# A change to a kernel

A Trainium2 kernel in raw Bass. Each change is traced through the code before it is run; then its result is given, and at the end why.

## The inputs

From the reference program:

~~~python
kernel_name = 'mk_gps_d1_gnn_r8_bff6d9'
~~~

The reference program's inputs, by name, type and shape:

~~~text
x: float32 [384, 1024]
src: int32 [12288]
dst: int32 [12288]
edge_type_5: int32 [12288]
L0_gnn_edge_type_weights: float32 [4]
L0_gnn_wq: float32 [1024, 1024]
L0_gnn_bq: float32 [1024]
L0_gnn_wk: float32 [1024, 1024]
L0_gnn_bk: float32 [1024]
L0_gnn_wv: float32 [1024, 1024]
L0_gnn_bv: float32 [1024]
L0_gnn_wiq: float32 [1024, 1024]
L0_gnn_biq: float32 [1024]
L0_gnn_wik: float32 [1024, 1024]
L0_gnn_bik: float32 [1024]
L0_gnn_wiv: float32 [1024, 1024]
L0_gnn_biv: float32 [1024]
L0_gnn_wo: float32 [1024, 1024]
L0_gnn_bo: float32 [1024]
L0_mix_Wq: float32 [1024, 1024]
L0_mix_bq: float32 [1024]
L0_mix_Wk: float32 [1024, 1024]
L0_mix_bk: float32 [1024]
L0_mix_Wv: float32 [1024, 1024]
L0_mix_bv: float32 [1024]
L0_mix_Wo: float32 [1024, 1024]
L0_mix_bo: float32 [1024]
L0_ffn_base_W: float32 [1024, 1024]
L0_ffn_base_b: float32 [1024]
L0_ffn_disc_mu: float32 [8, 1024]
L0_ffn_disc_sigma: float32 [8, 1024]
L0_ffn_down_W: float32 [8, 1024, 64]
L0_ffn_down_b: float32 [8, 64]
L0_ffn_up_W: float32 [8, 64, 1024]
L0_ffn_up_b: float32 [8, 1024]
L0_ffn_conv_W: float32 [8, 1024, 1024]
L0_ffn_conv_b: float32 [8, 1024]
~~~

## The kernel

This version passes the check below. Parts that the changes do not touch are left out, as marked.

~~~python
from contextlib import ExitStack
import concourse.bass as bass
from concourse import mybir
F32 = mybir.dt.float32
F32R = mybir.dt.float32r
I32 = mybir.dt.int32
U32 = mybir.dt.uint32
ALU = mybir.AluOpType
ACT = mybir.ActivationFunctionType
X = mybir.AxisListType.X
ds = bass.ds
P = 128
N = 384
D = 1024
NT = N // P
KB = D // P
HD = 64
HALF = 512
E = 12288
CH = E // P
CJ = 3
STEPS = CH // CJ
STREAMS = 4
DEEP = CH // STREAMS
QUARTERS = (1, 2, 3, 0)
DEAD = 262144.0
EXPERTS = 8
R = 64
EPS = 1e-5
SCALE = 1.0 / HD ** 0.5
ABSENT = -1e30
SLOTS = 3
WARM = 21
FILL = 4
FIRST = 32
QUAD = 32
NQ = P // QUAD
JOBS = 40
SPARE = 4
A_SLOTS = (0, 1, 2, SLOTS + SPARE - 1)
A_USES = [(A_SLOTS[a % 4], a // 4) for a in range(FIRST)]
A_BANKS = (0, 1, 6, 7)
DEPTH = len(A_SLOTS) - 1
def slot_use(r):
    return r % SLOTS, FIRST // 4 + r // SLOTS
V2_JOBS = ((0, 1, 2, 3), (5, 6, 7, 8))
K2_FIRST = 4
def pair_jobs(j):
    first = 9 + 4 * j
    if j == KB - 1:
        return None, first + 1, first, first + 2
    return first, first + 1, first + 2, first + 3
TAIL = [slot_use(JOBS + b) for b in range(23)]
SPARE_FIRST = (0, 0, 0, FIRST // 4)
C_USES = TAIL[:16]
E_USES = [(SLOTS + n, SPARE_FIRST[n]) for n in range(SPARE)] + TAIL[16:20]
V_USES = [(SLOTS + n, SPARE_FIRST[n] + 1) for n in range(SPARE)] + TAIL[20:23] + [(SLOTS, 2)]
BIAS_ROW = 96
def score_bank(h, t):
    return 1 if h and t == NT - 1 else 2 + 3 * h + t
V2_BANKS = ((2, 3, 4), (5, 6, 7))
C_BANKS = ((3, 4, 6), (0, 5, 2))
E_BANKS = ((3, 2, 6), (0, 4, 5))
V_BANKS = (1, 7)
LN_BANKS = ((6, 4, 2), (6, 4, 0))
C_ID, C_TRI, C_ONES, C_EIDX, C_ONE, C_ALL = 0, 128, 256, 384, 392, 520
def gps_layer(nc, x, out, weights, conv, down, upT, up_b, down_b, conv_b, disc, bias_cols,
              rows, edge_weights, edge_rows, edge_cols, consts):
    with ExitStack() as ctx:
        def sb(name, shape, dt):
            return ctx.enter_context(nc.sbuf_tensor(name, shape, dt))
        def sem(name):
            return ctx.enter_context(nc.semaphore(name))
        key_dram = nc.dram_tensor("key_dram", [CH, P], F32, kind="Internal").ap()
        turn_dram = [nc.dram_tensor(f"turn{h}", [P, NT * N], F32, kind="Internal").ap() for h in range(2)]
        tables = [nc.dram_tensor(f"table{g}", [N * N, 1], F32, kind="Internal").ap() for g in range(STREAMS)]
# ... lines 77 to 82 left out
        T2 = [sb(f"T2_{c}", [P, KB, N], F32R) for c in ("hi", "lo")]
        Q2 = sb("Q2", [P, KB, N], F32)
        V2 = sb("V2", [P, KB, N], F32)
        mask = sb("mask", [P, NT, N], F32)
        U = sb("U", [P, 6 * D], F32)
# ... lines 88 to 94 left out
        sq_q = U[:, 2304:2688]
        sq_k = U[:, 2688:3072]
        mix_v = U[:, 3072:3456]
# ... lines 98 to 104 left out
        feat = [T2[c][:, KB - 1, :] for c in range(2)]
# ... lines 106 to 113 left out
        ew_t = sb("ew_t", [P, 8], F32)
        v2f = V2[:].rearrange("p k n -> p (k n)")
        erow_i = v2f[0:CH, 0:2 * P].bitcast(I32)
        erow = v2f[0:CH, 2 * P:4 * P]
        ecol_i = v2f[:, 4 * P:4 * P + 3 * CH].bitcast(I32)
        v2_rows = v2f.rearrange("p (t d) -> p t d", t=NT)
        ecol = v2f[:, 1536:1536 + 3 * CH]
        ekey = v2f[:, 1824:1824 + CH]
        evalue = sb("evalue", [P, CH], F32)
        typed = [evalue[:]] + [v2f[:, 1024 + c * CH:1024 + (c + 1) * CH] for c in range(4)]
        dup = v2f[:, 1920:1920 + CH]
        where = sb("where", [P, CH], I32)
        stats = sb("stats", [P, NT, 2, 6], F32)
# ... lines 127 to 133 left out
        PS = ctx.enter_context(nc.psum_tensor("PS", [P, 8, HALF], F32))
# ... lines 135 to 203 left out
        vh_ready = sem("vh_ready")
        vs_ready = sem("vs_ready")
# ... lines 206 to 222 left out
        o_summed = sem("o_summed")
        oh_ready = sem("oh_ready")
        ol_ready = sem("ol_ready")
        sq_done = sem("sq_done")
        sq_summed = sem("sq_summed")
        feat_exp = sem("feat_exp")
        feat_hi = sem("feat_hi")
        feat_ready = sem("feat_ready")
        coeff_done = sem("coeff_done")
        mixv_ready = sem("mixv_ready")
        mix_ready = sem("mix_ready")
        mh_ready = sem("mh_ready")
        ml_ready = sem("ml_ready")
# ... lines 236 to 274 left out
        def _(sp):
            def load_weights(slot, use, src):
                sp.wait_ge(lo_ready[slot], use + 1)
                sp.dma_start(raw[slot][:], src).then_inc(w_in[slot], 16)
# ... lines 279 to 283 left out
            load_weights(*A_USES[1], weights[1])
            sp.dma_start(cst[:, C_TRI:C_ALL], consts[:, C_TRI:C_ALL]).then_inc(cst_in, 16)
            sp.dma_start(erow_i, edge_rows).then_inc(edges_in, 16)
            sp.dma_start(ecol_i, edge_cols).then_inc(edges_in, 16)
            sp.dma_start(bias[:], bias_cols).then_inc(const_in, 16)
            sp.dma_start(disc_in[:], disc).then_inc(const_in, 16)
            load_weights(*A_USES[2], weights[2])
# ... lines 291 to 304 left out
            def blocks_out(j, h):
                sp.wait_ge(block_ready, j * 6 + 3 * h + 3)
                if j:
                    sp.wait_ge(turned_in[h], 64 * j)
                sp.dma_start(turn_dram[h], blocks).then_inc(block_out, 16)
            def turned_back(j, h):
                sp.wait_ge(block_out, 16 * (2 * j + h + 1))
                if h and j:
                    sp.wait_ge(pT_ready, 2 * j)
                for c in range(NQ):
                    sp.dma_start(landing[h][c * QUAD:(c + 1) * QUAD, :].rearrange("j (a y) -> j a y", a=NQ),
                                 turn_dram[h].rearrange("(a j) (c y) -> c j a y", a=NQ, c=NQ)[c]
                                 ).then_inc(turned_in[h], 16)
# ... lines 318 to 326 left out
                load_weights(*slot_use(n + 2), weights[34 + n])
                turned_back(j, 1)
                load_weights(*slot_use(n + 3), weights[35 + n])
            for b in range(5, 16):
                load_weights(*C_USES[b], weights[72 + b])
                if b == 5:
                    sp.wait_ge(vs_ready, KB)
                if b == 7:
                    sp.wait_ge(score_read, KB * 6 + 1)
                if 5 <= b < 9:
                    load_weights(*E_USES[(b - 5)], weights[72 + 16 + (b - 5)])
            for e in range(4, 8):
                load_weights(*E_USES[e], weights[72 + 16 + e])
# ... lines 340 to 357 left out
        def _(pool):
            def split_lo(slot, use):
                pool.wait_ge(hi_ready[slot], use + 1)
                pool.tensor_tensor(w_lo[slot][:], raw[slot][:], w_hi[slot][:].bitcast(F32),
                                   ALU.subtract).then_inc(lo_ready[slot], 1)
            pool.dma_start(ew[:], edge_weights.partition_broadcast(P)).then_inc(ew_in, 16)
            given = [(lo_ready[s], 1) for s in range(SLOTS + SPARE)] + [
# ... lines 365 to 387 left out
                if g == 0:
                    pool.wait_ge(lo_ready[A_SLOTS[3]], FIRST // 4 + 1)
                pool.dma_start(into, tables[g].rearrange("(t p n) o -> p t (n o)", t=NT, p=P)).then_inc(
                    table_in[g - 1] if g else first_mask_in, 16)
            def mix_lo(j):
                pool.wait_ge(mh_ready, j + 1)
                pool.tensor_tensor(T2[1][:, j, :], mix_v, T2[0][:, j, :].bitcast(F32),
                                   ALU.subtract).then_inc(ml_ready, 1)
            def out_lo(j):
                pool.wait_ge(oh_ready, j + 1)
                high, low = (T0[c][:, j, :].rearrange("p (t a i) -> p a t i", t=NT, a=NQ) for c in range(2))
                pool.tensor_tensor(low, attn_o.rearrange("p (a t i) -> p a t i", t=NT, a=NQ), high.bitcast(F32),
                                   ALU.subtract).then_inc(ol_ready, 1)
            def values(j):
                mine = v2_rows[:, :, j * P:(j + 1) * P].rearrange("p t (h d) -> p t h d", h=2)
                pool.wait_ge(v_copied, 2 * NT)
                if j:
                    pool.wait_ge(pv_done, 2 * j)
                pool.tensor_copy(vs[:, :, :, 0:HD], mine).then_inc(vh_ready, 1)
                pool.wait_ge(vh_ready, j + 1)
                pool.tensor_tensor(vs[:, :, :, HD:P], mine, vs[:, :, :, 0:HD].bitcast(F32),
                                   ALU.subtract).then_inc(vs_ready, 1)
            for j in range(KB):
                if j:
                    pool.wait_ge(vs_ready, j)
                    mix_lo(j - 1)
                    pool.wait_ge(ml_ready, j)
                values(j)
                if j:
                    pool.wait_ge(vs_ready, j + 1)
                    out_lo(j - 1)
                    pool.wait_ge(ol_ready, j)
                if j == KB - 1:
                    pool.wait_ge(ql_ready, KB)
                    pool.dma_start(row_bo, rows[0:2, :].partition_broadcast(P)).then_inc(rows_in, 16)
            mix_lo(KB - 1)
            pool.wait_ge(ml_ready, KB)
            pool.wait_ge(pT_ready, KB * 2 - 1)
            pool.wait_ge(block_ready, KB * 6)
            pool.wait_ge(feat_ready, KB)
            pool.dma_start(x_rows, x.rearrange("(t p) d -> p t d", p=P)).then_inc(xr_in, 16)
            out_lo(KB - 1)
            pool.wait_ge(ol_ready, KB)
            pool.wait_ge(w_used[C_USES[15][0]], C_USES[15][1] + 2)
            pool.memset(t0l[:, 0:2 * D].bitcast(F32), 0.0).then_inc(aug_zero, 1)
            pool.wait_ge(aug_zero, 1)
# ... lines 434 to 446 left out
        def _(act):
            def split_hi(slot, use):
                act.wait_ge(w_in[slot], use * 16 + 16)
                act.wait_ge(w_used[slot], use + 1)
                act.activation(w_hi[slot][:], raw[slot][:], ACT.Copy).then_inc(hi_ready[slot], 1)
            def guess_rstd(n):
                t = n % NT
                act.wait_ge(var_ready, t + 3)
                act.activation(rstd[:, 1, t:t + 1], rstd[:, 0, t:t + 1], ACT.Sqrt).then_inc(rstd_guess, 1)
            def norm_rows(which, done):
                guess_rstd(NT * which)
                guess_rstd(NT * which + 1)
                act.wait_ge(rstd_ready, 2)
                act.activation(xn_rows[:, 1, :], x_rows[:, 1, :], ACT.Identity, scale=rstd[:, 2, 1:2],
                               bias=rstd[:, 3, 1:2]).then_inc(done, 1)
                guess_rstd(NT * which + 2)
            def turned(t, which=0):
                b = LN_BANKS[which][t]
                return PS[:, b:b + 2, :].rearrange("p b (k n) -> p (b k) n", k=4), slice(t * P, (t + 1) * P)
            for t in range(NT):
                act.dma_start(x_rows[:, t, HALF:D], x[t * P:(t + 1) * P, HALF:D]).then_inc(x_in[t][1], 16)
            act.dma_start(cst[:, 0:C_TRI], consts[:, 0:C_TRI]).then_inc(id_in, 16)
            act.wait_ge(warm_ready, 1)
            act.activation(tiny[:, 24:25], w_lo[2][:, 0:1].bitcast(F32), ACT.Sqrt)
# ... lines 471 to 477 left out
            for t in range(NT):
                act.wait_ge(xt_turned, t + 1)
                banks, r = turned(t)
                ks = slice(0, 4 if t == 2 else KB)
                act.activation(xT[0][:, ks, r], banks[:, ks, :], ACT.Copy).then_inc(xt_hi, 1)
                if t == 0:
                    split_hi(*A_USES[0])
# ... lines 485 to 507 left out
            def v2_out(half):
                slot, use = slot_use(V2_JOBS[half][3])
                for t in range(NT):
                    if half and t < NT - 1:
                        act.wait_ge(v_tile, t + 1)
                    else:
                        act.wait_ge(w_used[slot], use + 2)
                    act.activation(v2_rows[:, t, half * HALF:(half + 1) * HALF], PS[:, V2_BANKS[half][t], :],
                                   ACT.Copy).then_inc(v_copied, 1)
            def k2_hi(j, r):
                slot, use = slot_use(r)
                act.wait_ge(w_used[slot], use + 2)
                act.activation(k_part[0], PS[:, 0, 0:N], ACT.Identity,
                               bias=bias[:, 4 * KB + j:4 * KB + j + 1]).then_inc(kh_ready, 1)
            def q2_hi(j):
                if j:
                    act.wait_ge(score_done, 6 * j)
                act.activation(q_part[0][:], Q2[:, j, :], ACT.Copy).then_inc(qh_ready, 1)
            for r in range(9):
                if r < 8:
# ... lines 528 to 537 left out
            def turned_hi(j, h):
                act.wait_ge(turned_in[h], 64 * (j + 1))
                act.wait_ge(pv_done, 2 * j + h)
                act.activation(probT[0][:].rearrange("p m (a x) -> p a m x", a=NQ),
                               landing[h].rearrange("p (a m x) -> p a m x", a=NQ, m=NT),
                               ACT.Copy).then_inc(pT_hi, 1)
            def pair(j):
                rk, rq, rm, rv = pair_jobs(j)
                last = j == KB - 1
                ahead = [slot_use(9 + 4 * j + n) for n in range(1, 5)]
                def exps(h):
                    act.wait_ge(nmax_ready, j * 2 + (h + 1))
                    for t in range(NT):
                        act.activation(prob[:, h, t, :], prob[:, h, t, :], ACT.Exp, bias=nmax[:, h, t:t + 1],
                                       scale=SCALE, accum_out=ssum[:, h, t:t + 1]).then_inc(exp_done, 1)
                def normalise(h):
                    act.wait_ge(recip_done, j * 2 + (h + 1))
                    for t in range(NT):
                        act.activation(prob[:, h, t, :], prob[:, h, t, :], ACT.Copy,
                                       scale=rsum[:, h, t:t + 1]).then_inc(prob_ready, 1)
                def square(dst, bank, n, r):
                    slot, use = slot_use(r)
                    act.wait_ge(w_used[slot], use + 2)
                    act.activation(dst, PS[:, bank, 0:N], ACT.Square,
                                   bias=bias[:, n * KB + j:n * KB + j + 1]).then_inc(sq_done, 1)
                split_hi(*ahead[0])
                split_hi(*ahead[1])
                if not last:
                    q2_hi(j + 1)
                exps(0)
                exps(1)
                if last:
                    split_hi(*ahead[2])
                else:
                    k2_hi(j + 1, rk)
                normalise(0)
                if j:
                    pv_copy(j - 1, 0)
                    turned_hi(j - 1, 1)
                normalise(1)
                if j:
                    mix_hi(j - 1)
                    act.wait_ge(feat_ready, j)
                square(sq_q, 1, 6, rq)
                if not last:
                    split_hi(*ahead[2])
                square(sq_k, 0, 7, rm)
                if j:
                    pv_copy(j - 1, 1)
                act.wait_ge(sq_summed, j + 1)
                act.activation(sq_q, sq_q, ACT.Exp, scale=-0.5).then_inc(feat_exp, 1)
                act.wait_ge(feat_exp, j + 1)
                act.activation(feat[0], sq_q, ACT.Copy).then_inc(feat_hi, 1)
                split_hi(*ahead[3])
                turned_hi(j, 0)
                if j:
                    out_hi(j - 1)
                mix_value(j, rv)
            def mix_value(j, rv):
                slot, use = slot_use(rv)
                act.wait_ge(w_used[slot], use + 2)
                if j:
                    act.wait_ge(ml_ready, j)
                act.activation(mix_v, PS[:, 1, 0:N], ACT.Identity,
                               bias=bias[:, 8 * KB + j:8 * KB + j + 1]).then_inc(mixv_ready, 1)
            def pv_copy(j, h):
                act.wait_ge(pv_done, j * 2 + (h + 1))
                if j and h == 0:
                    act.wait_ge(ol_ready, j)
                rows_in_psum = slice(64 * (1 - h), 64 * (1 - h) + 64)
                act.activation(attn_o[64 * h:64 * h + 64, :], PS[rows_in_psum, 7, 0:N],
                               ACT.Copy).then_inc(pv_copied, 1)
            def mix_hi(j):
                act.wait_ge(mix_ready, j + 2)
                act.activation(T2[0][:, j, :], mix_v, ACT.Copy).then_inc(mh_ready, 1)
            def out_hi(j):
                act.wait_ge(o_summed, j * 2 + 3)
                act.activation(T0[0][:, j, :].rearrange("p (t a i) -> p a t i", t=NT, a=NQ),
                               attn_o.rearrange("p (a t i) -> p a t i", t=NT, a=NQ), ACT.Copy).then_inc(oh_ready, 1)
            for j in range(KB):
                pair(j)
            mix_hi(KB - 1)
            split_hi(*C_USES[2])
            split_hi(*C_USES[3])
            pv_copy(KB - 1, 0)
            turned_hi(KB - 1, 1)
            split_hi(*C_USES[4])
            pv_copy(KB - 1, 1)
            out_hi(KB - 1)
            def x2_high(t):
                act.wait_ge(x2_turned, t + 1)
                banks, r = turned(t, 1)
                act.activation(xT[0][:, :, r], banks, ACT.Copy).then_inc(x2_hi, 1)
            def x2_copy(t):
                act.wait_ge(x2_done, t + 1)
                banks, r = turned(t, 1)
                act.activation(xn_T[:, :, r], banks, ACT.Copy).then_inc(x2_copied, 1)
            act.wait_ge(pv_done, 2 * KB)
            for b in range(5, 16):
# ... lines 637 to 664 left out
            act.wait_ge(hdown_done, 1)
            act.activation(h_low[0:R, :], PS[R:2 * R, 7, 0:N], ACT.Copy).then_inc(hlow_ready, 1)
            split_hi(*V_USES[5])
            act.wait_ge(h_step, 2)
            act.activation(hT[0][0:R, :], h_sum[0:R, :], ACT.Copy).then_inc(hT_hi, 1)
            split_hi(*V_USES[6])
            split_hi(*V_USES[7])
            for half in range(2):
                slot, use = V_USES[4 * half + 3]
                act.wait_ge(w_used[slot], use + 2)
                act.activation(pc[0][0:BIAS_ROW, half * HALF:(half + 1) * HALF], PS[0:BIAS_ROW, V_BANKS[half], :],
                               ACT.Copy).then_inc(pc_hi, 1)
        @block.vector
        def _(dve):
            normed = [0]
            def step(ins):
                normed[0] += 1
                ins.then_inc(norm_step, 1)
                dve.wait_ge(norm_step, normed[0])
            def half_stats(t, c):
                dve.bn_stats(stats[:, t, c, :], x_rows[:, t, c * HALF:(c + 1) * HALF]).then_inc(norm_step, 1)
                normed[0] += 1
            def row_stats(t):
                dve.wait_ge(norm_step, normed[0])
                step(dve.bn_aggr(mv[:, t, :], stats[:, t, :, :].rearrange("p c s -> p (c s)")))
                dve.tensor_scalar(rstd[:, 0, t:t + 1], mv[:, t, 1:2], EPS, None, ALU.add).then_inc(var_ready, 1)
# ... lines 691 to 703 left out
            def turned(t, which=0):
                b = LN_BANKS[which][t]
                return PS[:, b:b + 2, :].rearrange("p b (k n) -> p (b k) n", k=4), slice(t * P, (t + 1) * P)
            dve.memset(w_lo[2][:, 0:P + HALF].bitcast(F32), 0.0).then_inc(warm_ready, 1)
            def first_stats(t):
                for c in range(2):
                    dve.wait_ge(x_in[t][c], 16)
                    half_stats(t, c)
            def first_var(ts):
                dve.wait_ge(norm_step, normed[0])
                for t in ts:
                    dve.bn_aggr(mv[:, t, :], stats[:, t, :, :].rearrange("p c s -> p (c s)")).then_inc(norm_step, 1)
                normed[0] += len(ts)
                dve.wait_ge(norm_step, normed[0])
                c = slice(ts[0], ts[-1] + 1)
                dve.tensor_scalar(rstd[:, 0, c], mv[:, c, 1], EPS, None, ALU.add).then_inc(var_ready, 1)
            def first_roots(ts, guess):
                c = slice(ts[0], ts[-1] + 1)
                v, y, z = (rstd[:, n, c] for n in range(3))
                dve.wait_ge(rstd_guess, guess)
                step(dve.reciprocal(y, y))
                step(dve.tensor_tensor(z, y, v, ALU.mult))
                step(dve.scalar_tensor_tensor(out=z, in0=z, scalar=-0.5, in1=y, op0=ALU.mult, op1=ALU.mult))
                step(dve.scalar_tensor_tensor(out=z, in0=z, scalar=1.5, in1=y, op0=ALU.add, op1=ALU.mult))
# ... lines 728 to 739 left out
            def split_weights(slot, use):
                dve.wait_ge(hi_ready[slot], use + 1)
                dve.tensor_tensor(w_lo[slot][:], raw[slot][:], w_hi[slot][:].bitcast(F32),
                                  ALU.subtract).then_inc(lo_ready[slot], 1)
# ... lines 744 to 810 left out
            def default_diagonal():
                dve.wait_ge(first_mask_in, 16)
                dve.wait_ge(id_in, 16)
                for t in range(NT):
                    dve.scalar_tensor_tensor(out=bare[:, t, :], in0=mask[:, t, t * P:(t + 1) * P], scalar=ABSENT,
                                             in1=ident, op0=ALU.is_equal, op1=ALU.mult).then_inc(diag_step, 1)
                dve.wait_ge(diag_step, NT)
                for t in range(NT):
                    dve.copy_predicated(mask[:, t, t * P:(t + 1) * P], bare[:, t, :].bitcast(U32),
                                        ew[:, 3:4].broadcast_to([P, P])).then_inc(diag_step, 1)
                dve.wait_ge(diag_step, 2 * NT)
            def merge_table(g):
                dve.wait_ge(table_in[g], 16)
                dve.tensor_scalar(present, later[g], ABSENT, None, ALU.not_equal).then_inc(mask_step, 1)
                dve.wait_ge(mask_step, 2 * g + 1)
                dve.copy_predicated(mask[:].rearrange("p t n -> p (t n)"),
                                    present.bitcast(U32).rearrange("p t n -> p (t n)"),
                                    later[g].rearrange("p t n -> p (t n)")).then_inc(mask_step, 1)
                dve.wait_ge(mask_step, 2 * g + 2)
# ... lines 830 to 842 left out
            def k2_lo(j):
                dve.wait_ge(kh_ready, j + 1)
                dve.scalar_tensor_tensor(out=k_part[1], in0=PS[:, 0, 0:N],
                                         scalar=bias[:, 4 * KB + j:4 * KB + j + 1], in1=k_part[0].bitcast(F32),
                                         op0=ALU.add, op1=ALU.subtract).then_inc(kl_ready, 1)
            def q2_lo(j):
                dve.wait_ge(qh_ready, j + 1)
                dve.tensor_tensor(q_part[1][:], Q2[:, j, :], q_part[0][:].bitcast(F32),
                                  ALU.subtract).then_inc(ql_ready, 1)
# ... lines 852 to 862 left out
            def pv_sum(j, h):
                r = slice(64 * h, 64 * h + 64)
                dve.wait_ge(pv_copied, j * 2 + (h + 1))
                dve.scalar_tensor_tensor(out=attn_o[r, :], in0=PS[r, 7, 0:N],
                                         scalar=bias[r, 5 * KB + j:5 * KB + j + 1], in1=attn_o[r, :],
                                         op0=ALU.add, op1=ALU.add).then_inc(o_summed, 1)
            def turned_lo(j, h):
                dve.wait_ge(pT_hi, 2 * j + h + 1)
                dve.tensor_tensor(probT[1][:].rearrange("p m (a x) -> p a m x", a=NQ),
                                  landing[h].rearrange("p (a m x) -> p a m x", a=NQ, m=NT),
                                  probT[0][:].rearrange("p m (a x) -> p a m x", a=NQ).bitcast(F32),
                                  ALU.subtract).then_inc(pT_ready, 1)
            def pair(j):
                last = j == KB - 1
                ahead = [slot_use(9 + 4 * j + n) for n in range(1, 5)]
                def softmax_in(h):
                    if j and h == 0:
                        dve.wait_ge(pT_ready, 2 * j - 1)
                    if j and h:
                        dve.wait_ge(block_ready, 6 * j)
                    for t in range(NT):
                        dve.wait_ge(score_done, j * 6 + (2 * t + h + 1))
                        dve.memset(tiny[:, 26 + 3 * h + t:27 + 3 * h + t], 0.0)
                        dve.tensor_tensor_reduce(prob[:, h, t, :], PS[:, score_bank(h, t), 0:N], mask[:, t, :], 1.0,
                                                 3.0 * ABSENT, ALU.add, ALU.max,
                                                 smax[:, h, t:t + 1]).then_inc(score_read, 1)
                    dve.wait_ge(score_read, j * 6 + (3 * h + 4))
                    dve.tensor_scalar(nmax[:, h, :], smax[:, h, :], -SCALE, None, ALU.mult).then_inc(nmax_ready, 1)
                def reciprocals(h):
                    dve.wait_ge(exp_done, j * 6 + (3 * h + 3))
                    dve.reciprocal(rsum[:, h, :], ssum[:, h, :]).then_inc(recip_done, 1)
                def turn_blocks(h):
                    dve.wait_ge(block_out, 16 * (2 * j + h))
                    for t in range(NT):
                        dve.wait_ge(prob_ready, j * 6 + 3 * h + t + 1)
                        dve.transpose(blocks.rearrange("p (c m t i) -> p t m c i", c=NQ, m=NT, t=NT)[:, t],
                                      prob[:, h, t, :].rearrange("p (m c i) -> p m c i", m=NT, c=NQ)
                                      ).then_inc(block_ready, 1)
                softmax_in(0)
                softmax_in(1)
                split_weights(*ahead[0])
                split_weights(*ahead[1])
                reciprocals(0)
                reciprocals(1)
                if last:
                    split_weights(*ahead[2])
                else:
                    q2_lo(j + 1)
                    k2_lo(j + 1)
                turn_blocks(0)
                if j:
                    pv_sum(j - 1, 0)
                    turned_lo(j - 1, 1)
                turn_blocks(1)
                if not last:
                    split_weights(*ahead[2])
                dve.wait_ge(sq_done, 2 * j + 2)
                dve.tensor_tensor(sq_q, sq_q, sq_k, ALU.add).then_inc(sq_summed, 1)
                if j:
                    pv_sum(j - 1, 1)
                dve.wait_ge(feat_hi, j + 1)
                dve.tensor_tensor(feat[1], sq_q, feat[0].bitcast(F32), ALU.subtract).then_inc(feat_ready, 1)
                split_weights(*ahead[3])
                turned_lo(j, 0)
                dve.wait_ge(coeff_done, j + 1)
                dve.wait_ge(mixv_ready, j + 2)
                dve.tensor_tensor(mix_v, PS[:, 0, 0:N], mix_v, ALU.mult).then_inc(mix_ready, 1)
            for j in range(KB):
                pair(j)
            split_weights(*C_USES[2])
            split_weights(*C_USES[3])
            pv_sum(KB - 1, 0)
            turned_lo(KB - 1, 1)
            split_weights(*C_USES[4])
            pv_sum(KB - 1, 1)
            def add_rows(r):
                if r:
                    dve.wait_ge(res_ready, r * NT)
                for t in range(NT):
                    dve.tensor_tensor(x_rows[:, t, :], x_rows[:, t, :], row_bo[:, r, :], ALU.add).then_inc(res_ready, 1)
            def add_sums(half, t):
                c = slice(half * HALF, (half + 1) * HALF)
                if half and t < NT - 1:
                    dve.wait_ge(c_done, t + 1)
                else:
                    slot, use = C_USES[8 * half + 7]
                    dve.wait_ge(w_used[slot], use + 2)
                dve.tensor_tensor(x_rows[:, t, c], PS[:, C_BANKS[half][t], :], x_rows[:, t, c],
                                  ALU.add).then_inc(x2_ready, 1)
            def x2_low(t):
                dve.wait_ge(x2_hi, t + 1)
                banks, r = turned(t, 1)
                dve.tensor_tensor(xT[1][:, :, r], banks, xT[0][:, :, r].bitcast(F32),
                                  ALU.subtract).then_inc(x2_done, 1)
            for b in range(5, 16):
                split_weights(*C_USES[b])
# ... lines 959 to 993 left out
            def lstep(ins):
                ls[0] += 1
                ins.then_inc(loss_step, 1)
                dve.wait_ge(loss_step, ls[0])
# ... lines 998 to 1027 left out
            def split_p(half):
                c = slice(half * HALF, (half + 1) * HALF)
                dve.wait_ge(pc_hi, half + 1)
                dve.tensor_tensor(pc[1][0:BIAS_ROW, c], PS[0:BIAS_ROW, V_BANKS[half], :],
                                  pc[0][0:BIAS_ROW, c].bitcast(F32), ALU.subtract).then_inc(pc_ready, 1)
# ... lines 1033 to 1054 left out
            def final_rows(half):
                c = slice(half * HALF, (half + 1) * HALF)
                for t in range(NT):
                    dve.wait_ge(y_done, half * NT + t + 1)
                    dve.tensor_tensor(x_rows[:, t, c], PS[:, E_BANKS[half][t], :], x_rows[:, t, c],
                                      ALU.add).then_inc(y_ready, 1)
# ... lines 1061 to 1063 left out
        def _(pe):
            def turn(t, turned, which=0, halves=False):
                for k in range(KB):
                    last = pe.transpose(PS[:, LN_BANKS[which][t] + k // 4, (k % 4) * P:(k % 4 + 1) * P],
                                        xn_rows[:, t, k * P:(k + 1) * P], ident)
                    if halves and k == 3:
                        last.then_inc(turned, 1)
                last.then_inc(turned, 1)
            def column_job(slot, use, src, bank):
                o = PS[:, bank, 0:N]
                pe.wait_ge(hi_ready[slot], use + 1)
                for part in range(2):
                    for k in range(KB):
                        pe.matmul(o, w_hi[slot][:, k * P:(k + 1) * P], src[part][:, k, :],
                                  start=(k == 0 and part == 0), stop=False)
                pe.wait_ge(lo_ready[slot], use + 2)
                for k in range(KB):
                    wl = w_lo[slot][:, k * P:(k + 1) * P]
                    last = pe.matmul(o, wl, src[0][:, k, :], start=False, stop=(k == KB - 1))
                last.then_inc(w_used[slot], 1)
            def rows_of(bank, src, weights_in, part, slot, kp, k2, t, start, stop):
                return pe.matmul(bank, src[part][:, 2 * kp + k2, t * P:(t + 1) * P],
                                 weights_in[slot][:, k2 * HALF:(k2 + 1) * HALF], start=start, stop=stop)
            def row_block(slot, use, src, banks, kp, first, final=False):
                pe.wait_ge(hi_ready[slot], use + 1)
                for part in range(2):
                    for k2 in range(2):
                        for t in range(NT):
                            rows_of(banks[t], src, w_hi, part, slot, kp, k2, t,
                                    first and part == 0 and k2 == 0, False)
                pe.wait_ge(lo_ready[slot], use + 2)
                for k2 in range(2):
                    for t in range(NT):
                        last = rows_of(banks[t], src, w_lo, 0, slot, kp, k2, t, False, final and k2 == 1)
                last.then_inc(w_used[slot], 1)
# ... lines 1099 to 1126 left out
            def first_part(r, ks):
                for k in ks:
                    pe.matmul(PS[:, A_BANKS[0], r], w_hi[A_SLOTS[0]][:, k * P:(k + 1) * P],
                              xT[0][:, k, r], start=(r.start == 0 and k == 0), stop=False)
            def whole_part(a, wide, part, start, stop):
                for k in range(KB):
                    last = pe.matmul(PS[:, A_BANKS[a], 0:N], wide[A_SLOTS[a]][:, k * P:(k + 1) * P],
                                     xT[part][:, k, :], start=(start and k == 0), stop=(stop and k == KB - 1))
                return last
# ... lines 1136 to 1171 left out
            def scores(j):
                pe.wait_ge(ql_ready, j + 1)
                pe.wait_ge(kl_ready, j + 1)
                for t in range(NT):
                    if j == 0:
                        pe.wait_ge(v_copied, NT + t + 1)
                    if t == NT - 1:
                        pe.wait_ge(mixv_ready, j + 1)
                    for n, (qc, kc) in enumerate(((0, 0), (1, 0), (0, 1))):
                        for h in range(2):
# ... lines 1182 to 1186 left out
            def pv(j, h):
                pe.wait_ge(pT_ready, j * 2 + (h + 1))
                pe.wait_ge(vs_ready, j + 1)
                pe.wait_ge(o_summed, j * 2 + (h + 1))
                for m in range(NT):
                    for part in range(2):
                        last = pe.matmul(PS[:, 7, 0:N], vs[:, m, h, :], probT[part][:, m, :],
                                         start=(m == 0 and part == 0), stop=(m == NT - 1 and part == 1))
                last.then_inc(pv_done, 1)
            def coefficients(j):
                pe.wait_ge(feat_hi, j + 1)
                pe.matmul(PS[:, 0, 0:N], head_ones[:], feat[0], start=True, stop=False)
                pe.wait_ge(feat_ready, j + 1)
                pe.matmul(PS[:, 0, 0:N], head_ones[:], feat[1], start=False, stop=True).then_inc(coeff_done, 1)
            pe.wait_ge(aprep, 3)
            for j in range(KB):
                rk, rq, rm, rv = pair_jobs(j)
                last_pair = j == KB - 1
                scores(j)
                if j:
                    pv(j - 1, 0)
                if last_pair:
                    pe.wait_ge(mix_ready, j + 1)
                    column_job(*slot_use(rm), xT, 0)
                    pe.wait_ge(score_read, j * 6 + 7)
                    column_job(*slot_use(rq), xT, 1)
                    pe.wait_ge(ml_ready, 2)
                    row_block(*C_USES[0], T2, [PS[:, b, :] for b in C_BANKS[0]], 0, True)
                else:
                    pe.wait_ge(mix_ready, j + 1)
                    column_job(*slot_use(rk), T1, 0)
                    pe.wait_ge(score_read, j * 6 + 7)
                    column_job(*slot_use(rq), xT, 1)
                    pe.wait_ge(kl_ready, j + 2)
                    column_job(*slot_use(rm), xT, 0)
                if j:
                    pv(j - 1, 1)
                pe.wait_ge(sq_done, 2 * j + 1)
                column_job(*slot_use(rv), xT, 1)
                pe.wait_ge(sq_done, 2 * j + 2)
                coefficients(j)
            for half in range(2):
                banks = [PS[:, b, :] for b in C_BANKS[half]]
                uses = C_USES[8 * half:8 * half + 8]
                for b in range(half == 0, 5 if half else 8):
                    pe.wait_ge(ol_ready if b >= 4 else ml_ready, 2 * (b % 4) + 2)
                    row_block(*uses[b], T2 if b < 4 else T0, banks, b % 4, b == 0, b == 7)
                    if half == 0 and b in (1, 2):
# ... lines 1235 to 1264 left out
            def y_sums(half):
                c = slice(half * HALF, (half + 1) * HALF)
                pe.wait_ge(pc_ready, half + 1)
                for t in range(NT):
                    r = slice(t * P, (t + 1) * P)
                    o = PS[:, E_BANKS[half][t], :]
                    pe.matmul(o, hT[0][:, r], pc[0][:, c], start=False, stop=False)
                    pe.matmul(o, hT[1][:, r], pc[0][:, c], start=False, stop=False)
                    pe.matmul(o, hT[0][:, r], pc[1][:, c], start=False, stop=True).then_inc(y_done, 1)
            def x_down():
                pe.wait_ge(down_ready, 1)
                for k in range(KB):
                    for part in range(2):
                        last = pe.matmul(PS[:, 7, 0:N], wd[:, k, :], xT[part][:, k, :],
                                         start=(k == 0 and part == 0), stop=(k == KB - 1 and part == 1))
                last.then_inc(hdown_done, 1)
# ... lines 1281 to 1300 left out
            y_sums(1)
def columns(w):
    return w.reshape(KB, P, KB, P).transpose(2, 1, 0, 3).reshape(KB, P, D)
def halves(w):
    return w.reshape(4, 2, P, 2, HALF).transpose(3, 0, 2, 1, 4).reshape(8, P, D)
def kernel(**inputs):
    import numpy as np
    import concourse.bacc as bacc
    from concourse.bass_utils import run_bass_kernel_spmd
    a = {k.replace("L0_", ""): np.asarray(v) for k, v in inputs.items()}
    first = [columns(a["gnn_" + n].T) for n in ("wq", "wk", "wv", "wiq")]
    v2, k2 = halves(a["gnn_wiv"].T), columns(a["gnn_wik"].T)
    mixer = [columns(a["mix_" + n]) for n in ("Wq", "Wk", "Wv")]
    pairs = [v2[0:4], k2[0:1], v2[4:8]]
    for j in range(KB - 1):
        pairs += [k2[j + 1:j + 2]] + [m[j:j + 1] for m in mixer]
    pairs += [mixer[n][KB - 1:KB] for n in (1, 0, 2)]
    wo, mo = halves(a["gnn_wo"].T), halves(a["mix_Wo"])
    outs = [mo[0:4], wo[0:4], mo[4:8], wo[4:8]]
    weights = np.concatenate(first + pairs + outs + [halves(a["ffn_base_W"].T)])
    conv = np.concatenate([halves(a["ffn_conv_W"][e].T) for e in range(EXPERTS)])
    names = ["gnn_bq", "gnn_bk", "gnn_bv", "gnn_biq", "gnn_bik", "gnn_biv", "mix_bq", "mix_bk", "mix_bv"]
    disc = np.stack([a["ffn_disc_mu"], a["ffn_disc_sigma"]]).reshape(2, EXPERTS, KB, P)
    edges = [e.reshape(STREAMS, DEEP, P)[list(QUARTERS)].transpose(1, 0, 2).reshape(CH, P)
             for e in (a["src"], a["dst"], a["edge_type_5"])]
    lane = np.arange(P)
    consts = np.zeros((P, C_ALL), np.float32)
    consts[:, C_ID:C_ID + P] = np.eye(P)
    consts[:, C_TRI:C_TRI + P] = lane[None, :] > lane[:, None]
    consts[:, C_ONES:C_ONES + P] = lane[None, :] // HD == lane[:, None] // HD
    consts[:, C_EIDX:C_EIDX + EXPERTS] = np.arange(EXPERTS)
    consts[:, C_ONE:C_ONE + P] = 1.0
    arrays = {
        "x": a["x"],
        "weights": weights,
        "conv": conv,
        "down": a["ffn_down_W"].reshape(EXPERTS, KB, P, R).transpose(0, 2, 1, 3),
        "upT": a["ffn_up_W"].reshape(EXPERTS, R, KB, P).transpose(0, 3, 2, 1),
        "up_b": a["ffn_up_b"].reshape(EXPERTS, KB, P).transpose(0, 2, 1),
        "down_b": a["ffn_down_b"].reshape(EXPERTS, R, 1),
        "conv_b": a["ffn_conv_b"],
        "disc": disc.transpose(3, 0, 1, 2),
        "bias_cols": np.concatenate([a[n].reshape(KB, P) for n in names]).T,
        "rows": np.stack([a["gnn_bo"], a["mix_bo"], a["ffn_base_b"]]),
        "edge_weights": a["gnn_edge_type_weights"],
        "edge_rows": np.concatenate(edges[:2], axis=1),
        "edge_cols": np.concatenate([e.T for e in edges], axis=1),
        "consts": consts,
    }
    arrays = {k: np.ascontiguousarray(v) for k, v in arrays.items()}
    nc = bacc.Bacc("TRN2", target_bir_lowering=False, num_devices=1)
    args = {k: nc.dram_tensor(k, v.shape, mybir.dt.from_np(v.dtype), kind="ExternalInput").ap()
            for k, v in arrays.items()}
    out = nc.dram_tensor("out", (N, D), F32, kind="ExternalOutput").ap()
# ... lines 1355 to 1358 left out
~~~

## The check

Each version is built for the chip and then run in the instruction-level simulator with its race detector on. The run must end, and the outputs must be finite and agree with the reference within bounds. A version can fail by a data race, a semaphore race, a deadlock, NaN or inf, wrong values, a read of memory that it has not written, or a refusal by the build. The simulator fills memory that was never written with NaN and refuses most reads of bytes that still belong to an earlier tile.

## Change 1, to the kernel above

~~~diff
--- before.py
+++ after.py
@@ -41,10 +41,14 @@
 A_USES = [(A_SLOTS[a % 4], a // 4) for a in range(FIRST)]
 A_BANKS = (0, 1, 6, 7)
 DEPTH = len(A_SLOTS) - 1
+def adds(j):
+    return j - j // GROUP
 def slot_use(r):
     return r % SLOTS, FIRST // 4 + r // SLOTS
 V2_JOBS = ((0, 1, 2, 3), (5, 6, 7, 8))
 K2_FIRST = 4
+GROUP = 4
+SHARE = HD // GROUP
 def pair_jobs(j):
     first = 9 + 4 * j
     if j == KB - 1:
@@ -117,6 +121,10 @@
         erow = v2f[0:CH, 2 * P:4 * P]
         ecol_i = v2f[:, 4 * P:4 * P + 3 * CH].bitcast(I32)
         v2_rows = v2f.rearrange("p (t d) -> p t d", t=NT)
+        feat_sum = v2_rows[:, :, 0:P]
+        rows_of_three = "p (t n) -> p t n"
+        def raw_value(j):
+            return v2_rows[:, :, j * P:(j + 1) * P] if j else mix_v.rearrange(rows_of_three, t=NT)
         ecol = v2f[:, 1536:1536 + 3 * CH]
         ekey = v2f[:, 1824:1824 + CH]
         evalue = sb("evalue", [P, CH], F32)
@@ -226,6 +234,7 @@
         sq_done = sem("sq_done")
         sq_summed = sem("sq_summed")
         feat_exp = sem("feat_exp")
+        feat_added = sem("feat_added")
         feat_hi = sem("feat_hi")
         feat_ready = sem("feat_ready")
         coeff_done = sem("coeff_done")
@@ -330,7 +339,7 @@
             for b in range(5, 16):
                 load_weights(*C_USES[b], weights[72 + b])
                 if b == 5:
-                    sp.wait_ge(vs_ready, KB)
+                    sp.wait_ge(ml_ready, KB)
                 if b == 7:
                     sp.wait_ge(score_read, KB * 6 + 1)
                 if 5 <= b < 9:
@@ -391,7 +400,8 @@
                     table_in[g - 1] if g else first_mask_in, 16)
             def mix_lo(j):
                 pool.wait_ge(mh_ready, j + 1)
-                pool.tensor_tensor(T2[1][:, j, :], mix_v, T2[0][:, j, :].bitcast(F32),
+                high, low = (T2[c][:, j, :].rearrange(rows_of_three, t=NT) for c in range(2))
+                pool.tensor_tensor(low, raw_value(j), high.bitcast(F32),
                                    ALU.subtract).then_inc(ml_ready, 1)
             def out_lo(j):
                 pool.wait_ge(oh_ready, j + 1)
@@ -408,10 +418,10 @@
                 pool.tensor_tensor(vs[:, :, :, HD:P], mine, vs[:, :, :, 0:HD].bitcast(F32),
                                    ALU.subtract).then_inc(vs_ready, 1)
             for j in range(KB):
-                if j:
+                if j >= GROUP:
                     pool.wait_ge(vs_ready, j)
-                    mix_lo(j - 1)
-                    pool.wait_ge(ml_ready, j)
+                    mix_lo(j - GROUP)
+                    pool.wait_ge(ml_ready, j - GROUP + 1)
                 values(j)
                 if j:
                     pool.wait_ge(vs_ready, j + 1)
@@ -420,8 +430,9 @@
                 if j == KB - 1:
                     pool.wait_ge(ql_ready, KB)
                     pool.dma_start(row_bo, rows[0:2, :].partition_broadcast(P)).then_inc(rows_in, 16)
-            mix_lo(KB - 1)
-            pool.wait_ge(ml_ready, KB)
+            for j in range(KB - GROUP, KB):
+                mix_lo(j)
+                pool.wait_ge(ml_ready, j + 1)
             pool.wait_ge(pT_ready, KB * 2 - 1)
             pool.wait_ge(block_ready, KB * 6)
             pool.wait_ge(feat_ready, KB)
@@ -575,9 +586,12 @@
                     pv_copy(j - 1, 0)
                     turned_hi(j - 1, 1)
                 normalise(1)
+                if j >= GROUP:
+                    mix_hi(j - GROUP)
                 if j:
-                    mix_hi(j - 1)
-                    act.wait_ge(feat_ready, j)
+                    act.wait_ge(feat_exp, j)
+                if j > 1:
+                    act.wait_ge(feat_added, adds(j - 1))
                 square(sq_q, 1, 6, rq)
                 if not last:
                     split_hi(*ahead[2])
@@ -585,10 +599,14 @@
                 if j:
                     pv_copy(j - 1, 1)
                 act.wait_ge(sq_summed, j + 1)
-                act.activation(sq_q, sq_q, ACT.Exp, scale=-0.5).then_inc(feat_exp, 1)
-                act.wait_ge(feat_exp, j + 1)
-                act.activation(feat[0], sq_q, ACT.Copy).then_inc(feat_hi, 1)
+                if j and j % GROUP == 0:
+                    act.wait_ge(coeff_done, j // GROUP)
+                act.activation(sq_q.rearrange(rows_of_three, t=NT) if j % GROUP else feat_sum,
+                               sq_q.rearrange(rows_of_three, t=NT), ACT.Exp, scale=-0.5).then_inc(feat_exp, 1)
                 split_hi(*ahead[3])
+                if j % GROUP == GROUP - 1:
+                    act.wait_ge(feat_added, adds(j))
+                    act.activation(feat[0].rearrange(rows_of_three, t=NT), feat_sum, ACT.Copy).then_inc(feat_hi, 1)
                 turned_hi(j, 0)
                 if j:
                     out_hi(j - 1)
@@ -596,9 +614,8 @@
             def mix_value(j, rv):
                 slot, use = slot_use(rv)
                 act.wait_ge(w_used[slot], use + 2)
-                if j:
-                    act.wait_ge(ml_ready, j)
-                act.activation(mix_v, PS[:, 1, 0:N], ACT.Identity,
+                act.wait_ge(vs_ready, j + 1)
+                act.activation(raw_value(j), PS[:, 1, 0:N].rearrange(rows_of_three, t=NT), ACT.Identity,
                                bias=bias[:, 8 * KB + j:8 * KB + j + 1]).then_inc(mixv_ready, 1)
             def pv_copy(j, h):
                 act.wait_ge(pv_done, j * 2 + (h + 1))
@@ -609,18 +626,22 @@
                                ACT.Copy).then_inc(pv_copied, 1)
             def mix_hi(j):
                 act.wait_ge(mix_ready, j + 2)
-                act.activation(T2[0][:, j, :], mix_v, ACT.Copy).then_inc(mh_ready, 1)
+                act.activation(T2[0][:, j, :].rearrange(rows_of_three, t=NT), raw_value(j),
+                               ACT.Copy).then_inc(mh_ready, 1)
             def out_hi(j):
                 act.wait_ge(o_summed, j * 2 + 3)
                 act.activation(T0[0][:, j, :].rearrange("p (t a i) -> p a t i", t=NT, a=NQ),
                                attn_o.rearrange("p (a t i) -> p a t i", t=NT, a=NQ), ACT.Copy).then_inc(oh_ready, 1)
             for j in range(KB):
                 pair(j)
-            mix_hi(KB - 1)
+            mix_hi(KB - 4)
+            mix_hi(KB - 3)
             split_hi(*C_USES[2])
             split_hi(*C_USES[3])
             pv_copy(KB - 1, 0)
             turned_hi(KB - 1, 1)
+            mix_hi(KB - 2)
+            mix_hi(KB - 1)
             split_hi(*C_USES[4])
             pv_copy(KB - 1, 1)
             out_hi(KB - 1)
@@ -920,13 +941,24 @@
                 dve.tensor_tensor(sq_q, sq_q, sq_k, ALU.add).then_inc(sq_summed, 1)
                 if j:
                     pv_sum(j - 1, 1)
-                dve.wait_ge(feat_hi, j + 1)
-                dve.tensor_tensor(feat[1], sq_q, feat[0].bitcast(F32), ALU.subtract).then_inc(feat_ready, 1)
+                if j % GROUP:
+                    dve.wait_ge(feat_exp, j + 1)
+                    if adds(j) > 1:
+                        dve.wait_ge(feat_added, adds(j) - 1)
+                    dve.tensor_tensor(feat_sum, feat_sum, sq_q.rearrange(rows_of_three, t=NT),
+                                      ALU.add).then_inc(feat_added, 1)
                 split_weights(*ahead[3])
+                if j % GROUP == GROUP - 1:
+                    dve.wait_ge(feat_hi, j // GROUP + 1)
+                    high, low = (f.rearrange(rows_of_three, t=NT) for f in feat)
+                    dve.tensor_tensor(low, feat_sum, high.bitcast(F32), ALU.subtract).then_inc(feat_ready, 1)
                 turned_lo(j, 0)
-                dve.wait_ge(coeff_done, j + 1)
-                dve.wait_ge(mixv_ready, j + 2)
-                dve.tensor_tensor(mix_v, PS[:, 0, 0:N], mix_v, ALU.mult).then_inc(mix_ready, 1)
+                if j % GROUP == GROUP - 1:
+                    dve.wait_ge(coeff_done, j // GROUP + 1)
+                    dve.wait_ge(mixv_ready, j + 2)
+                    for i in range(j - GROUP + 1, j + 1):
+                        dve.tensor_tensor(raw_value(i), PS[:, 0, 0:N].rearrange(rows_of_three, t=NT), raw_value(i),
+                                          ALU.mult).then_inc(mix_ready, 1)
             for j in range(KB):
                 pair(j)
             split_weights(*C_USES[2])
@@ -1194,9 +1226,9 @@
                                          start=(m == 0 and part == 0), stop=(m == NT - 1 and part == 1))
                 last.then_inc(pv_done, 1)
             def coefficients(j):
-                pe.wait_ge(feat_hi, j + 1)
+                pe.wait_ge(feat_hi, j // GROUP + 1)
                 pe.matmul(PS[:, 0, 0:N], head_ones[:], feat[0], start=True, stop=False)
-                pe.wait_ge(feat_ready, j + 1)
+                pe.wait_ge(feat_ready, j // GROUP + 1)
                 pe.matmul(PS[:, 0, 0:N], head_ones[:], feat[1], start=False, stop=True).then_inc(coeff_done, 1)
             pe.wait_ge(aprep, 3)
             for j in range(KB):
@@ -1206,14 +1238,17 @@
                 if j:
                     pv(j - 1, 0)
                 if last_pair:
-                    pe.wait_ge(mix_ready, j + 1)
+                    pe.wait_ge(sq_done, 2 * j)
                     column_job(*slot_use(rm), xT, 0)
                     pe.wait_ge(score_read, j * 6 + 7)
                     column_job(*slot_use(rq), xT, 1)
                     pe.wait_ge(ml_ready, 2)
                     row_block(*C_USES[0], T2, [PS[:, b, :] for b in C_BANKS[0]], 0, True)
                 else:
-                    pe.wait_ge(mix_ready, j + 1)
+                    if j % GROUP == 0:
+                        pe.wait_ge(mix_ready, j + 1)
+                    else:
+                        pe.wait_ge(sq_done, 2 * j)
                     column_job(*slot_use(rk), T1, 0)
                     pe.wait_ge(score_read, j * 6 + 7)
                     column_job(*slot_use(rq), xT, 1)
@@ -1223,8 +1258,9 @@
                     pv(j - 1, 1)
                 pe.wait_ge(sq_done, 2 * j + 1)
                 column_job(*slot_use(rv), xT, 1)
-                pe.wait_ge(sq_done, 2 * j + 2)
-                coefficients(j)
+                if j % GROUP == GROUP - 1:
+                    pe.wait_ge(sq_done, 2 * j + 2)
+                    coefficients(j)
             for half in range(2):
                 banks = [PS[:, b, :] for b in C_BANKS[half]]
                 uses = C_USES[8 * half:8 * half + 8]
@@ -1310,12 +1346,15 @@
     a = {k.replace("L0_", ""): np.asarray(v) for k, v in inputs.items()}
     first = [columns(a["gnn_" + n].T) for n in ("wq", "wk", "wv", "wiq")]
     v2, k2 = halves(a["gnn_wiv"].T), columns(a["gnn_wik"].T)
-    mixer = [columns(a["mix_" + n]) for n in ("Wq", "Wk", "Wv")]
+    lane = np.arange(P)
+    turned = np.concatenate([(2 * GROUP * (j // GROUP) + lane // SHARE) * HD + SHARE * (j % GROUP) + lane % SHARE
+                             for j in range(KB)])
+    mixer = [columns(a["mix_" + n][:, turned]) for n in ("Wq", "Wk", "Wv")]
     pairs = [v2[0:4], k2[0:1], v2[4:8]]
     for j in range(KB - 1):
         pairs += [k2[j + 1:j + 2]] + [m[j:j + 1] for m in mixer]
     pairs += [mixer[n][KB - 1:KB] for n in (1, 0, 2)]
-    wo, mo = halves(a["gnn_wo"].T), halves(a["mix_Wo"])
+    wo, mo = halves(a["gnn_wo"].T), halves(a["mix_Wo"][turned])
     outs = [mo[0:4], wo[0:4], mo[4:8], wo[4:8]]
     weights = np.concatenate(first + pairs + outs + [halves(a["ffn_base_W"].T)])
     conv = np.concatenate([halves(a["ffn_conv_W"][e].T) for e in range(EXPERTS)])
@@ -1323,11 +1362,10 @@
     disc = np.stack([a["ffn_disc_mu"], a["ffn_disc_sigma"]]).reshape(2, EXPERTS, KB, P)
     edges = [e.reshape(STREAMS, DEEP, P)[list(QUARTERS)].transpose(1, 0, 2).reshape(CH, P)
              for e in (a["src"], a["dst"], a["edge_type_5"])]
-    lane = np.arange(P)
     consts = np.zeros((P, C_ALL), np.float32)
     consts[:, C_ID:C_ID + P] = np.eye(P)
     consts[:, C_TRI:C_TRI + P] = lane[None, :] > lane[:, None]
-    consts[:, C_ONES:C_ONES + P] = lane[None, :] // HD == lane[:, None] // HD
+    consts[:, C_ONES:C_ONES + P] = lane[None, :] // SHARE == lane[:, None] // SHARE
     consts[:, C_EIDX:C_EIDX + EXPERTS] = np.arange(EXPERTS)
     consts[:, C_ONE:C_ONE + P] = 1.0
     arrays = {
@@ -1340,7 +1378,8 @@
         "down_b": a["ffn_down_b"].reshape(EXPERTS, R, 1),
         "conv_b": a["ffn_conv_b"],
         "disc": disc.transpose(3, 0, 1, 2),
-        "bias_cols": np.concatenate([a[n].reshape(KB, P) for n in names]).T,
+        "bias_cols": np.concatenate([(a[n][turned] if n.startswith("mix") else a[n]).reshape(KB, P)
+                                     for n in names]).T,
         "rows": np.stack([a["gnn_bo"], a["mix_bo"], a["ffn_base_b"]]),
         "edge_weights": a["gnn_edge_type_weights"],
         "edge_rows": np.concatenate(edges[:2], axis=1),
~~~

### Trace

1. Hunks in order.
 - `adds`, `GROUP = 4`, `SHARE = 16`: new constants.
 - `feat_sum = v2_rows[:, :, 0:P]` and `raw_value(j)`: `mix_v` for j = 0, otherwise slice j of V2.
 - Semaphore `feat_added`.
 - SP: the E load waits on `ml_ready` instead of `vs_ready`.
 - Pool: `mix_lo` uses `raw_value`, delayed by GROUP; the last four run after the loop.
 - ACT: `mix_hi(j - GROUP)`; new waits before `square`; Exp writes `feat_sum` when j % 4 == 0; `feat[0]` is copied once a group; `mix_value` waits on `vs_ready`; the tail `mix_hi` calls move.
 - DVE: adds into `feat_sum`; `feat[1]` and four multiplies once a group.
 - PE: `coefficients` once a group; bank 0 waits become `sq_done` or `mix_ready`.
 - Host: `turned` permutes mixer columns, biases and `mix_Wo` rows; the ones matrix goes to blocks of 16.

2. `adds(j) = j - j // GROUP`. Values for j = 1, 2, 3, 4, 5, 7 are 1, 2, 3, 3, 4, 6. The DVE adds run at j = 1, 2, 3, 5, 6, 7, so the count after pair j equals `adds(j)`. `GROUP` is defined after the function but before any call.

3. Can `square(sq_q)` overwrite a value still being read? At j = 1 ACT waits `feat_exp` 1, covering the Exp of pair 0. At j = 4 it waits `feat_exp` 4 and `feat_added` 3, covering the add of pair 3. At j = 5 it waits `feat_exp` 5 and `feat_added` 3; pair 4 has no add, and its Exp was the reader. `sq_k` is protected because ACT already waited `sq_summed, j + 1`. Closed.

4. Is `feat_sum` free when Exp replaces it at j = 4? ACT waits `coeff_done` 1. `coefficients(3)` waits `feat_hi` 1 and `feat_ready` 1, which follow the copy and the subtract, the two readers. Closed.

5. Is `feat_sum` free at j = 0? `values(0)` on Pool reads `v2_rows[:, :, 0:P]` and increments `vs_ready`. ACT's Exp in pair 0 waits only `sq_summed` 1; `if j and j % GROUP == 0` skips a wait. That chain goes through DVE, the squares and PE jobs. Outside Pool, the first printed waits on `vs_ready` are those of `mix_value(0)`, later on ACT, and `pv(0, 0)` in PE pair 1. No printed line orders the Pool read before the Exp write. In time the Pool read starts at `v_copied` 6, well before the Exp, but no edge is shown. Parts of the ACT and PE streams before the pairs are left out. This remains a possible race.

6. `raw_value(j)` for j ≥ 1 is written by `mix_value(j)` after `vs_ready, j + 1`, so `values(j)` has read that slice. DVE multiplies at j = 3 after `mixv_ready` 5; with the existing offset of one, all four values are in. `mix_ready` goes from 1 to 5. `mix_hi(0..3)` wait 2..5 and run in pairs 4..7. Closed.

7. PSUM bank 0: at j = 4, PE waits `mix_ready` 5, after all four multiplies read the bank. At j = 1, `sq_done` 2 covers the `sq_k` square of pair 0, the last reader. At j = 7, `sq_done` 14. In the C phase bank 0 is used in half 1, after `ml_ready` 8 at b = 3, which follows the last multiplies. Bank 1 is still guarded in `scores` by `mixv_ready, j + 1`. Closed.

8. Group-end cycle at j = 3: DVE adds after `feat_exp` 4, ACT copies `feat[0]` after `feat_added` 3, DVE subtracts after `feat_hi` 1, PE runs `coefficients(3)` and DVE multiplies after `coeff_done` 1. The DVE split before `feat_hi` needs `split_hi(*ahead[3])`, which ACT issues before the copy. No cycle. Pool's `mix_lo(3)` in trip 7 needs `mix_hi(3)` in ACT pair 7, which precedes `mix_value(7)`; `values(7)` then needs `pv(6, 1)`, which precedes the `rv` job on PE. No cycle there either.

9. Counts of semaphores whose increment rate fell. `feat_hi`: two in all; readers are `coefficients` (1, 2) and DVE (1, 2). `coeff_done`: two in all; readers ask 1 and 2. `feat_ready`: DVE increments only under `if j % GROUP == GROUP - 1`, at j = 3 and j = 7, so it ends at 2. `coefficients` asks 1 and 2. ACT's old wait `act.wait_ge(feat_ready, j)` is removed. Is there another waiter?

10. Yes. After its last `mix_lo` loop Pool still runs `pool.wait_ge(feat_ready, KB)`, which the diff shows as context only. KB = 8. Could a left-out line supply the other six? The old code waited `feat_ready, j + 1` in PE with one increment per pair, so eight was exactly the old total and there was no early offset; the diff changes no other increment. `feat_ready` stops at 2, so Pool never passes.

11. What hangs behind it: the `x_rows` DMA with `xr_in`, `out_lo(KB - 1)` giving `ol_ready` 8, and the `aug_zero` memset. PE's C phase waits `ol_ready` with `2 * (b % 4) + 2`, which reaches 8 at b = 7. PE therefore stops in half 0 and the sums never finish. This holds on every schedule.

12. Remaining: the host permutation. `turned` gives lane p the head 8·(j // 4) + p // 16 and inner index 16·(j % 4) + p % 16. Summing four blocks over groups of 16 lanes covers all 64 columns of a head, and biases and `mix_Wo` rows follow the same order. SP's `ml_ready, KB` is reachable, since `mix_lo(7)` precedes the stuck wait. The new views are 3-D, SBUF for Pool, with one PSUM input per DVE multiply. No fault there.

13. Forecast: the wait on `feat_ready` 8 against a final count of 2 is certain and stops the run. The unordered `feat_sum` write in pair 0 is a second, possible fault that a detector might report earlier. The certain one ranks first: a hang.

Verdict before the run: it deadlocks (chance of passing: 3 in 100).

### Result

The version failed with a data race.

~~~text
RaceCondition: Single-core race (core 0)
WRITE(V2) without proper synchronization with prior op READ(V2) which is Pool instruction #137, but this WRITE is only synchronized with Pool instructions through #29.
Prior Instruction I-1148 :  PL TensorTensor wait:S[vh_ready]>=1 out=[dt.float32r@vs_set+64:[[768, 128], [128, 6], [1, 64]]] in=[dt.float32@V2_set:[[3072, 128], [1024, 3], [1, 128]], dt.float32@vs_set:[[768, 128], [128, 6], [1, 64]]] op=AluOpType.subtract  update:S[vs_ready]++1
Current Instruction I-1541 : ACT Activation wait:S[sq_summed]>=1 out=[dt.float32@V2_set:[[3072, 128], [1024, 3], [1, 128]]] in=[dt.float32@U_set+2304:[[6144, 128], [1, 384]], 0, -0.5, 0] func=ActivationFunctionType.Exp  update:S[feat_exp]++1
~~~

## Trying a fix

Step 5 found it: Pool's `vs_ready` subtract I-1148 reads V2 columns 0-127, while Exp I-1541 waits only `sq_summed` 1. Exp needs `vs_ready` 1, used by `mix_value(0)` too late. Step 10's untouched Pool wait needs `KB // GROUP`: `feat_ready` ends at 2.

~~~diff
--- before.py
+++ after.py
@@ -436,5 +436,5 @@
             pool.wait_ge(pT_ready, KB * 2 - 1)
             pool.wait_ge(block_ready, KB * 6)
-            pool.wait_ge(feat_ready, KB)
+            pool.wait_ge(feat_ready, KB // GROUP)
             pool.dma_start(x_rows, x.rearrange("(t p) d -> p t d", p=P)).then_inc(xr_in, 16)
             out_lo(KB - 1)
@@ -600,4 +600,6 @@
                     pv_copy(j - 1, 1)
                 act.wait_ge(sq_summed, j + 1)
+                if j == 0:
+                    act.wait_ge(vs_ready, 1)
                 if j and j % GROUP == 0:
                     act.wait_ge(coeff_done, j // GROUP)
~~~

`vs_ready` 1 follows both Pool reads of slice 0, so the Exp write is ordered; `values(0)` needs nothing from pair 0 on ACT, so no cycle appears. `feat_ready` 2 follows the last add, whose completion `feat_added` 6 and `feat_hi` 2 carry, so `sq_q` is free for the `x_rows` load. The remaining risk is an alias of V2 or a further waiter in left-out lines, or values beyond the bounds. Chance of passing: 82 in 100.

The patched version passed the check.

The pass confirms that `vs_ready` 1 before the first Exp and the lower Pool count suffice together; no run tested either hunk alone, and the patched version was not run on a chip. The patch cures both faults and keeps the grouped coefficients. It gives up only the freedom of that Exp, and of the ACT instructions behind it, to run beside Pool's `values(0)`. The `vs_ready` wait in `mix_value(0)` is now redundant and could simply have moved ahead of the Exp.

## Why change 1 failed

The Trainium skill says that engines are ordered only by semaphores, so a read on Pool and a later write on ACT of the same bytes need an edge between them. Before the change, Exp wrote `sq_q` in place in `U`, and `mix_v` was also in `U`, so this overlap did not exist.

Whether a chip would ever be that late in the Pool read is not run: it starts at `v_copied` 6, while the Exp follows scores, matmuls and squares.

The second fault has its own rule: a wait for at least a count can pass only if the increments reach that count.

The trace in hindsight. Step 5 closed with "This remains a possible race", and step 13 then ranked the hang first because it was certain. Step 5 held back because parts of the ACT and PE streams are left out; the message shows that nothing in them orders the Pool read before the Exp. An unordered pair is reported when the second access runs, whatever the timing, and the Exp of pair 0 comes long before Pool's tail. The remark that the Pool read starts well before the Exp is therefore no protection.

Steps 9 and 10 hold. That hang was not reached in the failing run, and the patched version removes it.

To carry over. When a change reuses a buffer as scratch on another engine, look for a semaphore edge, direct or through other engines, from each engine's last read to the first write. Check the first trip too, where `if j` skips the guard. When two faults are found, rank the one met earlier in the program first, because a detector reports an unordered pair regardless of timing.
